# A change to a kernel

A Trainium2 kernel in raw Bass. Each change is traced through the code before it is run; then its result is given, and at the end why.

## The inputs

The reference program's inputs, by name, type and shape:

~~~text
x: float32 [128, 64, 128]
ctx_1024: float32 [128, 64, 128]
L0_attn_Wq: float32 [128, 1024]
L0_attn_bq: float32 [1024]
L0_attn_Wk: float32 [128, 1024]
L0_attn_bk: float32 [1024]
L0_attn_Wv: float32 [128, 1024]
L0_attn_bv: float32 [1024]
L0_attn_Wproj: float32 [1024, 128]
L0_attn_bproj: float32 [128]
L0_attn_wq_feat: float32 [64, 32]
L0_attn_wk_feat: float32 [64, 32]
L0_xattn_Wq: float32 [128, 128]
L0_xattn_bq: float32 [128]
L0_xattn_Wk: float32 [128, 128]
L0_xattn_bk: float32 [128]
L0_xattn_Wv: float32 [128, 128]
L0_xattn_bv: float32 [128]
L0_xattn_Wo: float32 [128, 128]
L0_xattn_bo: float32 [128]
L0_ffn_W_fc: float32 [512, 128]
L0_ffn_ln_w: float32 [512]
L0_ffn_ln_b: float32 [512]
L0_ffn_W_proj: float32 [128, 512]
~~~

## The kernel

This version passes the check below. Parts that the changes do not touch are left out, as marked.

~~~python
import numpy as np
import concourse.bass as bass
from concourse import mybir
from contextlib import ExitStack
NB = 128
T = 64
# ... lines 7 to 14 stand in the diff
    def wait_ge(self, sem, value):
        if self.value.get(sem.name, 0) < value:
# ... lines 17 to 33 stand in the diff
            (0.45, "flip", 0), (1.33, None, 0), (0.9, "qproj", 0), (1.50, None, 0), (0.1, "qspread", 0), (3.00, None, 0)]
    part += [(0.2, "qblock", j) for j in range(4)]
    return part + [(1.50, None, 0)] + [(0.3, "score", b) for b in range(8)] + [(1.00, None, 0)]
def parts_b2():
    part = [(0.1, "rows", 0), (2.69, None, 0)] + [(0.4, "prob", i) for i in range(4)]
# ... lines 39 to 54 left out
def parts_c():
    part = [(0.5, "flip3", 0), (0.80, None, 0), (1.9, "up", 0), (1.00, None, 0), (0.1, "stat", 0), (0.37, None, 0)]
# ... lines 57 to 61 left out
def plan():
    at = []
    def place(start, rank, s, part):
        whole, before = sum(c for c, _, _ in part), 0.0
# ... lines 66 to 71 left out
    for s in range(NG):
# ... lines 73 to 76 left out
        if s == 0:
            late = [("mh", i) for i in range(4)] + [("biasA", 0), ("bias2", 0), ("nbeta", 0), ("gam", 0), ("bias3", 0)]
# ... lines 79 to 87 left out
def decoder_kernel(nc, a, out):
    F32, F16, BF = mybir.dt.float32, mybir.dt.float16, mybir.dt.bfloat16
    ALU, ACT, AX = mybir.AluOpType, mybir.ActivationFunctionType, mybir.AxisListType
    SM = 8.0 ** -0.5
    two = range(2)
    with ExitStack() as ctx:
        def sb(name, cols, dt=F32, parts=128):
            return ctx.enter_context(nc.sbuf_tensor(name, [parts, cols], dt))
        def sem(name):
            return ctx.enter_context(nc.semaphore("s_" + name))
        PLAN = plan()
        bank = [ctx.enter_context(nc.psum_tensor(f"bank{i}", [128, 512], F32)) for i in range(8)]
        full = [sem(f"bank{i}_full") for i in range(8)]
        empty = [sem(f"bank{i}_empty") for i in range(8)]
        uses = {}
# ... lines 103 to 105 left out
        def filled(name, s, t=0):
            b, n = uses[name, s, t]
            return full[b], n
        def emptied(name, s, t=0):
            b, n = uses[name, s, t]
            return empty[b], n
        Qblk, PT, kp = [sb(f"Qblk{i}", 8192, F16) for i in two], [sb(f"PT{i}", 1024) for i in two], sb("kp", 2048)
        late = [Qblk[n][:, 2048 * i:2048 * i + 2048].bitcast(F32) for n in two for i in range(4)]
        both = Qblk[0][:, :].bitcast(F32)
        xs, xT, cxT = [sb(f"xs{i}", 512) for i in two], sb("xT", 512), [sb(f"cxT{i}", 512) for i in two]
# ... lines 116 to 137 stand in the diff
        Vblk = [sb(f"Vblk{i}", 2048) for i in two]
        mx, Mrow = [sb(f"mx{i}", 64) for i in two], [sb(f"Mrow{i}", 128, F16, 64) for i in two]
        OT = [sb(f"OT{i}", 256) for i in two]
        rs, cn, cT = [sb(f"rs{i}", 32, F32, 64) for i in two], [sb(f"cn{i}", 256, F32, 64) for i in two], [sb(f"cT{i}", 128) for i in two]
# ... lines 142 to 149 left out
        s_first, s_rest, s_xT = sem("first_weights"), sem("rest_weights"), sem("xT_loaded")
        s_xs, s_cx = [sem(f"xs{i}_loaded") for i in two], [sem(f"cxT{i}_loaded") for i in two]
        s_kspread, s_qspread, s_mrow = [sem(f"Ks{i}_spread") for i in two], sem("Qs_spread"), [sem(f"M{i}_spread") for i in two]
        s_y = [sem(f"y{i}_stored") for i in two]
# ... lines 154 to 166 stand in the diff
            w = Passed(e)
            def start(name, s, t=0):
                b, n = uses[name, s, t]
                if n > 1:
                    w.wait_ge(empty[b], n - 1)
                return bank[b], full[b]
            def fold(name, W, f):
                bk, done = start(name, 0)
                w.wait_ge(s_first, FIRST)
                for c in range(8):
                    m = e.matmul(bk[:, tile(c, 64)], W[:, tile(c)], f[:, :], start=True, stop=True)
# ... lines 178 to 187 stand in the diff
                w.wait_ge(s_rest, REST)
                r0 = 64 * (c % 2)
                for k in range(4):
# ... lines 191 to 193 left out
            def acc(name, lhs, rhs, row, n):
# ... lines 195 to 197 left out
                else:
                    w.wait_ge(s_const, 1)
                for c in range(n):
                    m = e.matmul(bk[:, 0:128], lhs[:, tile(c)], rhs[:, tile(c)], start=(c == 0), stop=(c == n - 1 and row is None))
                if row is not None:
                    m = e.matmul(bk[:, 0:128], ones[0:1, 0:128], row[0:1, :], start=False, stop=True)
# ... lines 204 to 241 stand in the diff
                w.wait_ge(s_xs[s % 2], 16 * (s // 2 + 1))
                w.wait_ge(*emptied("k", s, t))
                e.matmul(bk[:, :], xs[s % 2][r0:r0 + 64, tile(t)], kp[r0:r0 + 64, tile(t, 512)], start=True, stop=True).then_inc(done, 1)
            def cmat(s, b):
                bk, done = start("c", s, b)
                if s == 0 and b == 0:
                    for i in range(4):
                        w.wait_ge(*emptied("mh", 0, i))
                w.wait_ge(*emptied("g", s, b))
                for hh in range(H):
                    g_, j = hh // 4, hh % 4
                    m = e.matmul(bk[32 * j:32 * j + 32, tile(g_)], GT[b % 3][:, tile(hh, 32)], Mh[:, tile(hh)], start=True, stop=True)
# ... lines 254 to 272 stand in the diff
                for t in range(4):
                    w.wait_ge(s_ln["1"], 4 * s + t + 1)
                    m = e.transpose(bk[:, tile(t)], x1[s % 2][:, tile(t)], ident[:, :])
                m.then_inc(done, 1)
            def kproj(s):
                bk, done = start("kproj", s)
                w.wait_ge(s_rest, REST)
                w.wait_ge(s_cx[s % 2], 16 * (s // 2 + 1))
                e.matmul(bk[:, :], xWk[:, :], cxT[s % 2][:, :], start=True, stop=True).then_inc(done, 1)
            def qproj(s):
                bk, done = start("qproj", s)
                w.wait_ge(*emptied("flip", s))
                e.matmul(bk[:, :], xWq[:, :], x1T[:, :], start=True, stop=True).then_inc(done, 1)
            def vproj(s):
# ... lines 287 to 290 left out
            def score(s, b):
# ... lines 292 to 300 left out
            def rows(s):
# ... lines 302 to 304 left out
            def prob(s, i):
# ... lines 306 to 308 left out
                for gg in range(2):
                    g_ = 2 * hf + gg
# ... lines 311 to 315 left out
            def pv(s, t):
# ... lines 317 to 321 left out
                for hh in range(H):
                    g_, j = hh // 4, hh % 4
                    m = e.matmul(bk[32 * j:32 * j + 32, tile(g_, 64)], V4[s % 2][:, t * 16 + hh, :], PT[t % 2][:, tile(hh, 64)], start=True, stop=True)
                m.then_inc(done, 1)
            def unflip(s, t):
# ... lines 327 to 331 left out
            def reflip(s, t):
# ... lines 333 to 337 left out
            def proj(s, t):
# ... lines 339 to 341 left out
            def flip3(s):
# ... lines 343 to 347 left out
            def up(s, t):
# ... lines 349 to 353 left out
            def turn(s, t):
# ... lines 355 to 360 left out
            def down(s, t):
                bk, done = start("down", s, t)
                w.wait_ge(*emptied("turn", s, t))
# ... lines 364 to 366 left out
            for name, s, t in PLAN:
# ... lines 368 to 377 left out
                elif name == "bias2":
                    acc("bias2", xbv, xWo, bo, 1)
                elif name == "nbeta":
                    acc("nbeta", bvblk, Wpj, None, 8)
                elif name == "gam":
# ... lines 383 to 392 stand in the diff
            def copy(name, s, t, dst, parts=128, cols=512, scale=1.0, shape=None):
                bk = bank[uses[name, s, t][0]][0:parts, 0:cols]
                w.wait_ge(*filled(name, s, t))
                src = bk if shape is None else bk.rearrange(shape, k=4)
                e.activation(dst, src, ACT.Copy, scale=scale).then_inc(emptied(name, s, t)[0], 1)
            def hi(name, dst):
                w.wait_ge(*filled(name, 0))
                e.activation(dst[:, :], bank[uses[name, 0, 0][0]][:, :], ACT.Copy).then_inc(s_hi, 1)
# ... lines 401 to 442 stand in the diff
                copy("flip", s, 0, x1T[:, :])
            def qkproj(s, name, n, bias):
                if s > 0 and n == 0:
# ... lines 446 to 449 left out
                e.activation(Qh[n][:, :], bank[uses[name, s, 0][0]][:, :], ACT.Identity, bias=bias[:, 0:1]).then_inc(s_qkhi, 1)
            def vproj(s):
                p = s % 2
                w.wait_ge(s_zero, ZEROS)
                if s > 1:
                    w.wait_ge(*filled("pv", s - 2, 3))
                w.wait_ge(*filled("vproj", s))
                b3 = bank[uses["vproj", s, 0][0]][:, :].rearrange("p (n c) -> p n c", c=8)
                e.activation(V4[p][0:64, :, 0:8], b3[0:64], ACT.Copy)
                e.activation(V4[p][64:128, :, 9:17], b3[64:128], ACT.Copy).then_inc(emptied("vproj", s)[0], 1)
            def rows(s):
# ... lines 461 to 463 left out
            def prob(s, i):
                t, hf = i // 2, i % 2
                if t >= 2:
                    w.wait_ge(*filled("pv", s, t - 2))
                elif s > 0:
                    w.wait_ge(*filled("pv", s - 1, t + 2))
# ... lines 470 to 473 left out
                e.activation(PT[t % 2][:, tile(hf, 512)], bank[uses["prob", s, i][0]][:, :], ACT.Exp, scale=SM).then_inc(emptied("prob", s, i)[0], 1)
            def reflip(s, t):
# ... lines 476 to 480 left out
            def flip3(s):
# ... lines 482 to 484 left out
                e.activation(x2h[:, :], bank[uses["flip3", s, 0][0]][:, :], ACT.Copy).then_inc(s_x2h, 1)
            def up(s, t):
                if s > 0:
                    w.wait_ge(s_gl, 4 * s - 3 + t)
                w.wait_ge(*filled("up", s, t))
                e.activation(g[t][:, :], bank[uses["up", s, t][0]][:, :], ACT.Gelu).then_inc(emptied("up", s, t)[0], 1)
            def centre(s, t):
                n = 4 * s + t
                w.wait_ge(s_gn, n + 1)
                if n > 1:
                    w.wait_ge(*filled("turn", (n - 2) // 4, (n - 2) % 4))
                e.activation(gh[t % 2][:, 0:512], g[t][:, :], ACT.Copy).then_inc(s_gh, 1)
            def turn(s, t):
                n = 4 * s + t
                if n > 1:
                    w.wait_ge(*filled("down", (n - 2) // 4, (n - 2) % 4))
                w.wait_ge(*filled("turn", s, t))
                b16 = bank[uses["turn", s, t][0]][:, :].bitcast(F16)
                e.activation(gT[t % 2][:, :], b16, ACT.Copy).then_inc(emptied("turn", s, t)[0], 1)
            for name, s, t in PLAN:
                if name == "wq":
                    hi("wq", Wqf[0])
                elif name == "wk":
                    hi("wk", Wkf[0])
                elif name == "mh":
                    mh(t)
# ... lines 511 to 525 stand in the diff
                    cmat(s, t)
        def dve_program(e):
            w = Passed(e)
# ... lines 529 to 556 stand in the diff
                for n, W in enumerate((Wfc, Wpr)):
                    e.tensor_reduce(colsum[:, n:n + 1], W[:, :], AX.X, ALU.add, apply_absolute_value=True).then_inc(s_rows, 2)
                w.wait_ge(*filled("gam", 0))
                e.tensor_scalar(hg[:, 0:2], bk[:, 0:2], 1.0 / 65536, 1e-6, ALU.mult, ALU.add).then_inc(emptied("gam", 0)[0], 1)
                w.wait_ge(*emptied("gam", 0))
                e.tensor_scalar(hg[:, 2:4], hg[:, 0:2], -0.5, None, ALU.mult).then_inc(s_prep, 1)
# ... lines 563 to 605 stand in the diff
                if s > 1:
                    w.wait_ge(*filled("flip", s - 2))
                    w.wait_ge(s_x1b, s - 1)
                w.wait_ge(*filled("o", s, t))
                e.tensor_tensor(x1[p][:, tile(t)], bank[uses["o", s, t][0]][:, 0:128], xb[:, tile(t)], ALU.add).then_inc(emptied("o", s, t)[0], 1)
# ... lines 611 to 620 left out
            def normalise(k, s, x, ready):
                stats(k, s, [x[:, tile(t)] for t in range(4)], ready)
                w.wait_ge(s_rstd[k], s + 1)
                for t in range(4):
                    e.tensor_scalar(x[:, tile(t)], x[:, tile(t)], mv[k][:, 2 * t:2 * t + 1], rstd[k][:, t:t + 1], ALU.subtract, ALU.mult).then_inc(s_ln[k], 1)
# ... lines 626 to 632 left out
            def qblock(s, j):
# ... lines 634 to 648 left out
            def score(s, b):
# ... lines 650 to 652 left out
                e.tensor_reduce(mx[s % 2][:, b:64:8], bank[uses["score", s, b][0]][:, :].rearrange("p (n k) -> p n k", k=64), AX.X, ALU.max).then_inc(emptied("score", s, b)[0], 1)
            def pv(s, t):
# ... lines 655 to 659 left out
                e.tensor_copy(OT[t % 2][:, :], bank[uses["pv", s, t][0]][:, 0:256]).then_inc(emptied("pv", s, t)[0], 1)
            def unflip(s, t):
                n = 4 * s + t + 1
                b3 = bank[uses["unflip", s, t][0]][0:64, :].rearrange("p (h c) -> p h c", c=32)
                r3 = rs[t % 2][:, :].rearrange("p (h c) -> p h c", c=2)
# ... lines 665 to 675 left out
            def proj(s, t):
# ... lines 677 to 682 left out
                e.tensor_tensor(x2[p][:, tile(t)], bank[uses["proj", s, t][0]][:, 0:128], x1b[s % 3][:, tile(t)], ALU.add).then_inc(emptied("proj", s, t)[0], 1)
            def flip3(s):
                if s > 0:
                    w.wait_ge(*filled("up", s - 1, 3))
                w.wait_ge(s_x2h, s + 1)
                e.tensor_tensor(x2l[:, :], bank[uses["flip3", s, 0][0]][:, :], x2h[:, :], ALU.subtract).then_inc(emptied("flip3", s)[0], 1)
            def stat(s):
                if s > 0:
                    w.wait_ge(*emptied("down", s - 1, 3))
                stats("4", s, [g[t][:, :] for t in range(4)], "up")
            def centre(s, t):
                w.wait_ge(s_mv["4"], 4 * s + 4)
                e.scalar_tensor_tensor(g[t][:, :], g[t][:, :], mv["4"][:, 2 * t:2 * t + 1], lnw[:, :], ALU.subtract, ALU.mult).then_inc(s_gn, 1)
            def down(s, t):
# ... lines 697 to 701 left out
                w.wait_ge(*filled("down", s, t))
                e.scalar_tensor_tensor(yo[p][:, tile(t)], bank[uses["down", s, t][0]][:, 0:128], rstd["4"][:, t:t + 1], x2b[p][:, tile(t)],
                                       ALU.mult, ALU.add).then_inc(emptied("down", s, t)[0], 1)
            constants_()
            nth = 0
            for name, s, t in PLAN:
                if name == "wq":
                    lo("wq", 1, Wqf)
# ... lines 710 to 716 stand in the diff
                    gmat(s, t)
                elif name == "c" and t % 2 == 1:
                    cmat(s, t)
                elif name == "kproj":
# ... lines 721 to 727 left out
                elif name == "norm2":
                    normalise("2", s, x2[s % 2], "proj")
                elif name == "norm3":
                    normalise("3", s, yo[s % 2], "down")
                elif name == "flip3":
# ... lines 733 to 740 stand in the diff
                for i in two:
                    n = 5 * i
                    w.wait_ge(s_zero, n)
                    e.memset(Vblk[i][:, :], 0.0).then_inc(s_zero, 1)
                    w.wait_ge(s_zero, n + 1)
                    e.memset(V4[i][0:64, :, 8:9], 1.0).then_inc(s_zero, 1)
                    w.wait_ge(s_zero, n + 2)
                    e.memset(V4[i][64:128, :, 17:18], 1.0).then_inc(s_zero, 1)
                    w.wait_ge(s_zero, n + 3)
                    e.memset(Ks[i][:, :], 0.0).then_inc(s_zero, 1)
                    w.wait_ge(s_zero, n + 4)
                    w.wait_ge(s_rest, REST)
                    e.tensor_scalar(Ks[i][:, :], Ks[i][:, :], kone[:, 0:1], 1.0, ALU.add, ALU.mult).then_inc(s_zero, 1)
                w.wait_ge(s_zero, 10)
                e.memset(Qs[:, :], 0.0).then_inc(s_zero, 1)
            def split(s):
                p = s % 2
                w.wait_ge(s_xT, 16 * (s + 1))
                if s > 1:
                    w.wait_ge(*filled("q", s - 2, 3))
                e.tensor_copy(xh[p][:, :], xT[:, :]).then_inc(s_xh, 1)
                w.wait_ge(s_xh, s + 1)
                e.tensor_tensor(xl[p][:, :], xT[:, :], xh[p][:, :], ALU.subtract).then_inc(s_xl, 1)
            def addbias(dst, src, bias):
                return e.tensor_tensor(dst[:, :].rearrange("p (t d) -> p t d", t=4), src[:, :].rearrange("p (t d) -> p t d", t=4),
                                       bias[:, :].unsqueeze(1).to_broadcast([128, 4, 128]), ALU.add)
            def xbias(s):
                w.wait_ge(s_xs[s % 2], 16 * (s // 2 + 1))
                w.wait_ge(*emptied("biasA", 0))
# ... lines 770 to 779 stand in the diff
                w.wait_ge(s_ve[k], s + 1)
                w.wait_ge(s_const, 2)
                e.tensor_tensor(rstd[k][:, :], ve[k][:, :], mhalf[:, :], ALU.pow).then_inc(s_rstd[k], 1)
            def norm1(s):
# ... lines 784 to 787 left out
                w.wait_ge(*emptied("bias2", 0))
                if s > 2:
                    w.wait_ge(*emptied("proj", s - 3, 3))
                addbias(x1b[s % 3], x1[s % 2], bias2).then_inc(s_x1b, 1)
            def norm2(s):
# ... lines 793 to 796 left out
                w.wait_ge(*emptied("bias3", 0))
                if s > 1:
                    w.wait_ge(*emptied("down", s - 2, 3))
                addbias(x2b[s % 2], x2[s % 2], bias3).then_inc(s_x2b, 1)
            def norm3(s):
# ... lines 802 to 804 left out
            def stat(s):
                if s > 0:
                    w.wait_ge(*emptied("down", s - 1, 3))
                root("4", s)
            def centre(s, t):
                n = 4 * s + t
                w.wait_ge(s_gh, n + 1)
                e.tensor_tensor(gh[t % 2][:, 512:1024], g[t][:, :], gh[t % 2][:, 0:512], ALU.subtract).then_inc(s_gl, 1)
# ... lines 813 to 822 stand in the diff
                e.dma_start(small1[:, :], a["small1"]).then_inc(s_first, 16)
                e.dma_start(both[:, 0:2048], a["WqkT"]).then_inc(s_first, 16)
                e.dma_start(xT[:, :], a["xT"][0]).then_inc(s_xT, 16)
            def weights_rest():
                e.dma_start(both[:, 2048:4096], a["Wvp"]).then_inc(s_rest, 16)
                e.dma_start(small2[:, :], a["small2"]).then_inc(s_rest, 16)
                e.dma_start(Qblk[1][:, 0:3072].bitcast(F32), a["Wff"]).then_inc(s_rest, 16)
                e.dma_start(PT[0][:, :], a["bvblk"]).then_inc(s_rest, 16)
                e.dma_start(PT[1][:, :], a["bvrep"]).then_inc(s_rest, 16)
                e.dma_start(row1[:, :], a["row1"]).then_inc(s_rest, 16)
            def loadx(s):
                p = s % 2
                if s > 1:
                    w.wait_ge(*filled("g", s - 2, 7))
                    w.wait_ge(s_xb, s - 1)
                e.dma_start(xs[p][:, :], a["x_nat"][s]).then_inc(s_xs[p], 16)
                if s > 0:
                    w.wait_ge(s_xl, s)
                    e.dma_start(xT[:, :], a["xT"][s]).then_inc(s_xT, 16)
            def loadc(s):
                p = s % 2
                if s > 1:
                    w.wait_ge(*filled("vproj", s - 2))
                e.dma_start(cxT[p][:, :], a["cxT"][s]).then_inc(s_cx[p], 16)
            def spread(n, dst, which, done):
                for j in range(4):
                    for rep, part in enumerate(which):
                        r0 = 32 * j + 8 * rep
# ... lines 851 to 864 left out
            def rows(s):
# ... lines 866 to 868 left out
                for j in range(4):
                    r0 = 32 * (j // 2)
                    e.dma_start(Qblk[p][32 * j + 24:32 * j + 25, :].rearrange("p (m j n) -> p m j n", j=4, n=64)[:, :, j, :],
                                Mrow[p][r0:r0 + 32, 64 * (j % 2):64 * (j % 2) + 64]).then_inc(s_mrow[p], 16)
            def norm3(s):
# ... lines 874 to 885 left out
        def _(e):
            sp_program(e)
        @block.gpsimd
        def _(e):
            pool_program(e)
        @block.scalar
        def _(e):
            act_program(e)
        @block.vector
        def _(e):
            dve_program(e)
        @block.tensor
        def _(e):
            pe_program(e)
def constants():
    f = np.float32
# ... lines 902 to 910 stand in the diff
    import concourse.bacc as bacc
    from concourse.bass_utils import run_bass_kernel_spmd as run
    w = {k: np.asarray(v) for k, v in inputs.items()}
    f = np.float32
    A = {}
# ... lines 916 to 920 left out
    c = constants()
    WT = {k: pairs(w[f"L0_attn_W{k}"].T) for k in "qkv"}
    feat = {}
# ... lines 924 to 937 stand in the diff
    xW = [w[f"L0_xattn_W{k}"].T.reshape(128, 4, 4, 8).transpose(0, 2, 3, 1).reshape(128, 128) for k in "qk"]
# ... lines 939 to 945 stand in the diff
    arrays, aps = {}, {}
    for name, v in A.items():
        v = np.ascontiguousarray(v)
# ... lines 949 to 955 left out
~~~

## The check

Each version is built for the chip and then run in the instruction-level simulator with its race detector on. The run must end, and the outputs must be finite and agree with the reference within bounds. A version can fail by a data race, a semaphore race, a deadlock, NaN or inf, wrong values, a read of memory that it has not written, or a refusal by the build. The simulator fills memory that was never written with NaN and refuses most reads of bytes that still belong to an earlier tile.

## Change 1, to the kernel above

~~~diff
--- before.py
+++ after.py
@@ -7,8 +7,8 @@
 D = 128
 NG = 16
 H = 16
-SMALL1 = (0, 64, 128, 136, 144, 272)
-SMALL2 = (0, 128, 640, 768, 896, 1024, 1152, 1280, 1281, 1282, 1286, 1290, 1291)
+SMALL1 = (0, 64, 128, 136, 144, 176)
+SMALL2 = (0, 128, 640, 768, 896, 1024, 1152, 1280, 1281, 1282, 1286, 1294, 1295, 1423)
 class Passed:
     def __init__(self, e):
         self.e, self.value = e, {}
@@ -17,17 +17,17 @@
             self.e.wait_ge(sem, value)
             self.value[sem.name] = value
 PHASE = {"a": 0.0, "b1": 0.87, "b2": 1.82, "c": 2.94}
-BANKED = "k q D g c r dt o flip kproj vproj qproj score rows prob pv unflip reflip proj flip3 up turn down wq wk wb mh biasA bias2 nbeta gam bias3".split()
+BANKED = "k q ks kst dT bc g c o flip kproj vproj qproj score rows prob pv unflip reflip proj flip3 up turn down wq wk wb mh biasA bias2 nbeta gam bias3".split()
+ORDER_A = "k0 k1 k2 g0 g1 k3 c0 ks q0 c1 g2 g3 q1 xb kst c2 q2 c3 q3 g4 g5 c4 dT c5 g6 g7 c6 bc0 bc1 c7 bc2 bc3 . o0 o1 o2 o3"
 def parts_a():
-    cost = {"k": 0.7, "q": 0.9, "D": 0.9, "g": 0.9, "c": 1.2, "r": 0.5, "o": 1.2}
+    cost = {"k": 0.65, "q": 0.65, "ks": 0.6, "kst": 0.5, "dT": 1.0, "bc": 0.3, "g": 0.55, "c": 1.05, "o": 1.0, "xb": 0.1}
     part = []
-    for step in "k0 k1 k2 k3 q0 D0 g0 q1 D1 xb g1 c0 q2 D2 g2 c1 q3 D3 g3 c2 r0 g4 r1 c3 dt r2 g5 o0 c4 r3 g6 c5 o1 g7 c6 o2 c7 .. o3".split():
-        if step == "..":
-            part.append((1.20, None, 0))
-        elif step in ("xb", "dt"):
-            part.append((0.1, step, 0))
+    for step in ORDER_A.split():
+        if step == ".":
+            part.append((1.0, None, 0))
         else:
-            part.append((cost[step[0]], step[0], int(step[1])))
+            name = step.rstrip("0123456789")
+            part.append((cost[name], name, int(step[len(name):] or 0)))
     return part + [(0.5, "norm1", 0)]
 def parts_b1():
     part = [(0.9, "kproj", 0), (0.9, "vproj", 0), (0.50, None, 0), (0.1, "kspread", 0), (1.35, None, 0),
@@ -116,22 +116,22 @@
         small1, small2, row1 = sb("small1", SMALL1[-1]), sb("small2", SMALL2[-1]), sb("row1", 256, F32, 1)
         WqT, WkT, WvT, Wpj = late[0:4]
         Wfc, Wpr, lnb = late[4][:, 0:512], late[4][:, 512:1024], late[5][:, 0:512]
-        tmp, tpr, brow = late[5][:, 512:1024], late[6][:, 0:512], [late[6][0:1, 512:1024], late[7][0:1, 0:512], late[7][0:1, 512:1024]]
+        tmp, tpr = late[5][:, 512:1024], late[6][:, 0:512]
         bvblk, bvrep = PT
         bpj, bo = row1[0:1, 0:128], row1[0:1, 128:256]
-        fq, fk, bqT, bkT, ones2 = [small1[:, SMALL1[i]:SMALL1[i + 1]] for i in range(5)]
-        ident, lnw, xWq, xWk, xWv, xWo, xbv, xbq, xbk, jm, tmask, kone = [small2[:, SMALL2[i]:SMALL2[i + 1]] for i in range(12)]
+        fq, fk, bqT, bkT, ind = [small1[:, SMALL1[i]:SMALL1[i + 1]] for i in range(5)]
+        ident, lnw, xWq, xWk, xWv, xWo, xbv, xbq, xbk, jm, bm, kone, spr = [small2[:, SMALL2[i]:SMALL2[i + 1]] for i in range(13)]
         ones, mhalf = sb("ones", 128), sb("mhalf", 4)
         Mh = sb("Mh", 2048)
         Wqf, Wkf = [(sb(f"W{k}fh", 512, F16), sb(f"W{k}fl", 512, F16)) for k in "qk"]
-        onesb, qbias = sb("onesb", 128, BF), sb("qbias", 512, BF)
-        nbeta, biasA, bias2, bias3 = sb("nbeta", 512), sb("biasA", 128), sb("bias2", 128), sb("bias3", 128)
+        qb = sb("qb", 4)
+        nbeta, biasA, bias2, bias3 = sb("nbeta", 128), sb("biasA", 128), sb("bias2", 128), sb("bias3", 128)
         tfc, tpj, identh = sb("tfc", 512, F16), sb("tpj", 512, F16), sb("identh", 128, F16)
         colsum, hg = sb("colsum", 2), sb("hg", 4)
         xh, xl = [sb(f"xh{i}", 512, F16) for i in two], [sb(f"xl{i}", 512, F16) for i in two]
-        qn, prod, qT = [sb(f"qn{i}", 512) for i in range(4)], sb("prod", 512), sb("qT", 2048)
-        dsum, Dv, DT, xb = sb("dsum", 64), sb("Dv", 128), sb("DT", 128), sb("xb", 512)
-        GT, Cb = [sb(f"GT{i}", 512) for i in range(3)], [sb(f"Cb{i}", 512) for i in range(4)]
+        qT, xb = sb("qT", 2048), sb("xb", 512)
+        KS, KSz, De, Dv, Dblk = sb("KS", 512), sb("KSz", 1056), sb("De", 64), sb("Dv", 64), sb("Dblk", 512)
+        GT, Cb = [sb(f"GT{i}", 512) for i in range(3)], [sb(f"Cb{i}", 512) for i in range(8)]
         x1, x1b, x1T = [sb(f"x1{i}", 512) for i in two], [sb(f"x1b{i}", 512) for i in range(3)], sb("x1T", 512)
         Qh, Ql = [sb(f"Qh{i}", 512, F16) for i in two], [sb(f"Ql{i}", 512, F16) for i in two]
         Qs, Ks = sb("Qs", 2048, F16), [sb(f"Ks{i}", 2048, F16) for i in two]
@@ -154,13 +154,14 @@
         s_const, s_zero = sem("constants"), sem("zeros")
         s_hi, s_rows, s_prep = sem("prep_hi"), sem("prep_rows"), sem("prep_ternary")
         s_xh, s_xl = sem("xh"), sem("xl")
-        s_prod, s_dsum, s_deps, s_Dv, s_qn, s_xb = sem("prod"), sem("dsum"), sem("dsum_eps"), sem("Dv"), sem("qn"), sem("xb")
+        s_De, s_Dv, s_Dblk, s_xb = sem("D_eps"), sem("Dv"), sem("Dblk"), sem("xb")
         s_x1b, s_x2b = sem("x1b"), sem("x2b")
         s_qkhi, s_qblk, s_rs, s_cn = sem("QK_hi"), sem("Qblk"), sem("rs"), sem("cn")
         s_x2h, s_gn, s_gh, s_gl = sem("x2h"), sem("g_centred"), sem("g_hi"), sem("g_lo")
         s_st, s_mv, s_ve, s_rstd, s_ln = [{k: sem(f"ln{k}_{n}") for k in "1234"} for n in ("stats", "mean", "var_eps", "rstd", "done")]
         FIRST, REST, ZEROS = 32, 96, 11
-        kb, qb, Db, rb, gb, cb, ob = "k", "q", "D", "r", "g", "c", "o"
+        K4 = KSz[:, 0:1024].rearrange("p (b g c) -> p b g c", b=8, g=4)
+        Kown = KSz[:, :].rearrange("p (b r) -> p b r", b=8)[:, :, 0:128].rearrange("p b (g c) -> p g b c", g=4)[:, :, :, 0:4]
         def tile(t, w=128):
             return slice(t * w, t * w + w)
         def pe_program(e):
@@ -178,10 +179,10 @@
                 m.then_inc(done, 1)
             def fold_bias():
                 bk, done = start("wb", 0)
-                for c in range(8):
-                    o = bk[0:1, tile(c, 64)]
-                    e.matmul(o, bqT[:, c:c + 1], fq[:, :], start=True, stop=False)
-                    m = e.matmul(o, bkT[:, c:c + 1], fk[:, :], start=False, stop=True)
+                for half in two:
+                    o = bk[64 * half:64 * half + 64, 0:4]
+                    e.matmul(o, fq[:, :], bqT[:, half::2], start=True, stop=False)
+                    m = e.matmul(o, fk[:, :], bkT[:, half::2], start=False, stop=True)
                 m.then_inc(done, 1)
             def mh(c):
                 bk, done = start("mh", 0, c)
@@ -204,38 +205,49 @@
                 m.then_inc(done, 1)
             def gam():
                 bk, done = start("gam", 0)
-                w.wait_ge(s_rows, 10)
+                w.wait_ge(s_rows, 4)
                 e.matmul(bk[:, 0:2], ones[:, :], colsum[:, :], start=True, stop=True).then_inc(done, 1)
-            def logits(bk, s, t, W, stop):
-                e.matmul(bk[:, :], xh[s % 2][:, tile(t)], W[0][:, :], start=True, stop=False)
-                e.matmul(bk[:, :], xh[s % 2][:, tile(t)], W[1][:, :], start=False, stop=False)
-                return e.matmul(bk[:, :], xl[s % 2][:, tile(t)], W[0][:, :], start=False, stop=stop)
             def kexp(s, t):
                 bk, done = start("k", s, t)
                 w.wait_ge(s_xl, s + 1)
                 w.wait_ge(*emptied("wq", 0))
                 w.wait_ge(*emptied("wk", 0))
-                logits(bk, s, t, Wkf, True).then_inc(done, 1)
-            def qexp(s, t):
-                bk, done = start("q", s, t)
-                w.wait_ge(*emptied("wb", 0))
-                w.wait_ge(s_const, 3)
-                logits(bk, s, t, Wqf, False)
-                e.matmul(bk[:, :], onesb[:, :], qbias[:, :], start=False, stop=True).then_inc(done, 1)
-            def ksum(s, t):
-                bk, done = start("D", s, t)
-                w.wait_ge(*emptied("k", s, t))
-                e.matmul(bk[:, :], ones2[:, :], kp[:, tile(t, 512)], start=True, stop=True).then_inc(done, 1)
-            def qturn(s, t):
-                bk, done = start("r", s, t)
-                w.wait_ge(s_qn, 4 * s + t + 1)
+                e.matmul(bk[:, :], xh[s % 2][:, tile(t)], Wkf[0][:, :], start=True, stop=False)
+                e.matmul(bk[:, :], xh[s % 2][:, tile(t)], Wkf[1][:, :], start=False, stop=False)
+                e.matmul(bk[:, :], xl[s % 2][:, tile(t)], Wkf[0][:, :], start=False, stop=True).then_inc(done, 1)
+            def qexp(s, g_):
+                bk, done = start("q", s, g_)
+                w.wait_ge(s_xl, s + 1)
+                e.matmul(bk[:, :], Wqf[0][:, tile(g_)], xh[s % 2][:, :], start=True, stop=False)
+                e.matmul(bk[:, :], Wqf[0][:, tile(g_)], xl[s % 2][:, :], start=False, stop=False)
+                e.matmul(bk[:, :], Wqf[1][:, tile(g_)], xh[s % 2][:, :], start=False, stop=True).then_inc(done, 1)
+            def ksum(s):
+                bk, done = start("ks", s)
+                for t in range(4):
+                    w.wait_ge(*emptied("k", s, t))
+                for t in range(4):
+                    m = e.matmul(bk[32 * t:32 * t + 32, :], ind[:, :], kp[:, tile(t, 512)], start=True, stop=True)
+                m.then_inc(done, 1)
+            def ksum_turn(s):
+                bk, done = start("kst", s)
+                w.wait_ge(*emptied("ks", s))
                 for g_ in range(4):
-                    m = e.transpose(bk[:, tile(g_)], qn[t][:, tile(g_)], ident[:, :])
-                m.then_inc(done, 1)
-            def dturn(s):
-                bk, done = start("dt", s)
-                w.wait_ge(s_Dv, 4 * s + 4)
-                e.transpose(bk[:, 0:128], Dv[:, :], ident[:, :]).then_inc(done, 1)
+                    m = e.transpose(bk[:, tile(g_)], KS[:, tile(g_)], ident[:, :])
+                m.then_inc(done, 1)
+            def denom(s):
+                bk, done = start("dT", s)
+                w.wait_ge(*emptied("kst", s))
+                for g_ in range(4):
+                    w.wait_ge(*emptied("q", s, g_))
+                for b in range(8):
+                    for g_ in range(4):
+                        m = e.matmul(bk[32 * g_:32 * g_ + 32, 0:64], K4[:, b, g_, :], qT[:, g_ * 512 + b * 64:g_ * 512 + b * 64 + 64],
+                                     start=(b == 0), stop=(b == 7))
+                m.then_inc(done, 1)
+            def broadcast(s, g_):
+                bk, done = start("bc", s, g_)
+                w.wait_ge(s_Dblk, s + 1)
+                e.matmul(bk[:, :], spr[32 * g_:32 * g_ + 32, :], Dblk[32 * g_:32 * g_ + 32, :], start=True, stop=True).then_inc(done, 1)
             def gmat(s, b):
                 t, r0 = b // 2, 64 * (b % 2)
                 bk, done = start("g", s, b)
@@ -254,19 +266,20 @@
                 m.then_inc(done, 1)
             def outp(s, t):
                 bk, done = start("o", s, t)
-                w.wait_ge(*emptied("dt", s))
+                w.wait_ge(s_Dblk, s + 1)
                 if s == 0:
                     w.wait_ge(*emptied("nbeta", 0))
-                w.wait_ge(*emptied("r", s, t))
+                for g_ in range(4):
+                    w.wait_ge(*emptied("bc", s, g_))
                 w.wait_ge(*emptied("c", s, 2 * t))
                 w.wait_ge(*emptied("c", s, 2 * t + 1))
                 for bb in range(2):
-                    e.matmul(bk[64 * bb:64 * bb + 64, 0:128], DT[:, 64 * bb:64 * bb + 64], nbeta[:, tile(t)], start=True, stop=False)
+                    e.matmul(bk[64 * bb:64 * bb + 64, 0:128], Dblk[:, tile(2 * t + bb, 64)], nbeta[:, :], start=True, stop=False)
                 for g_ in range(4):
                     for bb in range(2):
                         b = 2 * t + bb
                         m = e.matmul(bk[64 * bb:64 * bb + 64, 0:128], qT[:, g_ * 512 + b * 64:g_ * 512 + b * 64 + 64],
-                                     Cb[b % 4][:, tile(g_)], start=False, stop=(g_ == 3))
+                                     Cb[b][:, tile(g_)], start=False, stop=(g_ == 3))
                 m.then_inc(done, 1)
             def flip(s):
                 bk, done = start("flip", s)
@@ -383,10 +396,10 @@
                     gam()
                 elif name == "bias3":
                     acc("bias3", lnb, tpr, None, 4)
-                elif name in ("dt", "flip", "kproj", "qproj", "vproj", "rows", "flip3"):
-                    {"dt": dturn, "flip": flip, "kproj": kproj, "qproj": qproj, "vproj": vproj, "rows": rows, "flip3": flip3}[name](s)
+                elif name in ("ks", "kst", "dT", "flip", "kproj", "qproj", "vproj", "rows", "flip3"):
+                    {"ks": ksum, "kst": ksum_turn, "dT": denom, "flip": flip, "kproj": kproj, "qproj": qproj, "vproj": vproj, "rows": rows, "flip3": flip3}[name](s)
                 elif name in BANKED:
-                    {"k": kexp, "q": qexp, "D": ksum, "g": gmat, "c": cmat, "r": qturn, "o": outp, "score": score, "prob": prob, "pv": pv,
+                    {"k": kexp, "q": qexp, "bc": broadcast, "g": gmat, "c": cmat, "o": outp, "score": score, "prob": prob, "pv": pv,
                      "unflip": unflip, "reflip": reflip, "proj": proj, "up": up, "turn": turn, "down": down}[name](s, t)
         def act_program(e):
             w = Passed(e)
@@ -401,42 +414,33 @@
             def mh(c):
                 o = Mh[:, :].rearrange("p (c k a n) -> p c k a n", c=2, k=4, a=2)[:, c // 2, :, c % 2, :]
                 copy("mh", 0, c, o, shape="p (k n) -> p k n")
-            def nbeta_(_):
-                bk = bank[uses["nbeta", 0, 0][0]]
-                w.wait_ge(*filled("nbeta", 0))
-                for t in range(4):
-                    m = e.activation(nbeta[:, tile(t)], bk[:, 0:128], ACT.Copy, scale=tmask[:, t:t + 1])
-                m.then_inc(emptied("nbeta", 0)[0], 1)
+            def nbeta_():
+                copy("nbeta", 0, 0, nbeta[:, :], cols=128, scale=-1e-6)
             def kexp(s, t):
                 if s > 0:
                     w.wait_ge(*filled("g", s - 1, 7))
                 w.wait_ge(*filled("k", s, t))
                 e.activation(kp[:, tile(t, 512)], bank[uses["k", s, t][0]][:, :], ACT.Exp).then_inc(emptied("k", s, t)[0], 1)
-            def qexp(s, t):
-                if s > 0:
-                    w.wait_ge(*filled("r", s - 1, t))
-                w.wait_ge(*filled("q", s, t))
-                e.activation(qn[t][:, :], bank[uses["q", s, t][0]][:, :], ACT.Exp).then_inc(emptied("q", s, t)[0], 1)
-            def qturn(s, t):
+            def qexp(s, g_):
+                w.wait_ge(*emptied("wb", 0))
                 if s > 0:
                     w.wait_ge(*filled("o", s - 1, 3))
-                copy("r", s, t, qT[:, :].rearrange("p (g n) -> p g n", g=4)[:, :, tile(t)], shape="p (k n) -> p k n")
-            def dturn(s):
-                if s > 0:
-                    w.wait_ge(*filled("o", s - 1, 3))
-                copy("dt", s, 0, DT[:, :], cols=128)
+                w.wait_ge(*filled("q", s, g_))
+                e.activation(qT[:, tile(g_, 512)], bank[uses["q", s, g_][0]][:, :], ACT.Exp, bias=qb[:, g_:g_ + 1]).then_inc(emptied("q", s, g_)[0], 1)
+            def ksum(s):
+                if s > 0:
+                    w.wait_ge(*filled("kst", s - 1))
+                copy("ks", s, 0, KS[:, :])
             def gmat(s, b):
                 if b >= 3:
                     w.wait_ge(*filled("c", s, b - 3))
                 elif s > 0:
-                    w.wait_ge(*filled("c", s - 1, 6 + b if b < 2 else 5))
+                    w.wait_ge(*filled("c", s - 1, (6, 7, 5)[b]))
                 copy("g", s, b, GT[b % 3][:, :])
             def cmat(s, b):
-                if b >= 4:
-                    w.wait_ge(*filled("o", s, b // 2 - 2))
-                elif s > 0:
-                    w.wait_ge(*filled("o", s - 1, b // 2 + 2))
-                copy("c", s, b, Cb[b % 4][:, :])
+                if s > 0:
+                    w.wait_ge(*filled("o", s - 1, b // 2))
+                copy("c", s, b, Cb[b][:, :])
             def flip(s):
                 if s > 0:
                     w.wait_ge(*filled("qproj", s - 1))
@@ -511,15 +515,15 @@
                 elif name in ("biasA", "bias2", "bias3"):
                     copy(name, 0, 0, {"biasA": biasA, "bias2": bias2, "bias3": bias3}[name][:, :], cols=128)
                 elif name == "nbeta":
-                    nbeta_(0)
+                    nbeta_()
                 elif name == "kproj":
                     qkproj(s, "kproj", 1, xbk)
                 elif name == "qproj":
                     qkproj(s, "qproj", 0, xbq)
-                elif name in ("dt", "flip", "vproj", "rows", "flip3"):
-                    {"dt": dturn, "flip": flip, "vproj": vproj, "rows": rows, "flip3": flip3}[name](s)
-                elif name in ("k", "q", "r", "prob", "reflip", "up", "centre", "turn"):
-                    {"k": kexp, "q": qexp, "r": qturn, "prob": prob, "reflip": reflip, "up": up, "centre": centre, "turn": turn}[name](s, t)
+                elif name in ("ks", "flip", "vproj", "rows", "flip3"):
+                    {"ks": ksum, "flip": flip, "vproj": vproj, "rows": rows, "flip3": flip3}[name](s)
+                elif name in ("k", "q", "prob", "reflip", "up", "centre", "turn"):
+                    {"k": kexp, "q": qexp, "prob": prob, "reflip": reflip, "up": up, "centre": centre, "turn": turn}[name](s, t)
                 elif name == "g" and t % 2 == 1:
                     gmat(s, t)
                 elif name == "c" and t % 2 == 0:
@@ -529,28 +533,13 @@
             def constants_():
                 e.memset(ones[:, :], 1.0).then_inc(s_const, 1)
                 e.memset(mhalf[:, :], -0.5).then_inc(s_const, 1)
-                e.memset(onesb[:, :], 1.0).then_inc(s_const, 1)
-                e.memset(qbias[:, :], 0.0).then_inc(s_const, 1)
-                e.memset(Dv[:, :], 0.0).then_inc(s_const, 1)
+                e.memset(KSz[:, :], 0.0).then_inc(s_const, 1)
             def lo(name, n, dst):
                 w.wait_ge(s_hi, n)
                 e.tensor_tensor(dst[1][:, :], bank[uses[name, 0, 0][0]][:, :], dst[0][:, :], ALU.subtract).then_inc(emptied(name, 0)[0], 1)
-            def bias_rows():
-                rest = [bank[uses["wb", 0, 0][0]][0:1, :], brow[0], brow[1]]
-                w.wait_ge(s_const, 4)
+            def bias_cols():
                 w.wait_ge(*filled("wb", 0))
-                for n in range(3):
-                    o = qbias[32 * n:32 * n + 1, :]
-                    if n > 0:
-                        w.wait_ge(s_rows, 3 * n)
-                    m = e.tensor_copy(o, rest[n])
-                    if n < 2:
-                        m.then_inc(s_rows, 1)
-                        w.wait_ge(s_rows, 3 * n + 1)
-                        e.tensor_copy(brow[2], o).then_inc(s_rows, 1)
-                        w.wait_ge(s_rows, 3 * n + 2)
-                        e.tensor_tensor(rest[n + 1], rest[n], brow[2], ALU.subtract).then_inc(s_rows, 1)
-                m.then_inc(emptied("wb", 0)[0], 1)
+                e.tensor_copy(qb[:, :], bank[uses["wb", 0, 0][0]][:, 0:4]).then_inc(emptied("wb", 0)[0], 1)
             def gam():
                 bk = bank[uses["gam", 0, 0][0]]
                 w.wait_ge(s_rest, REST)
@@ -563,43 +552,51 @@
                 w.wait_ge(s_prep, 1)
                 e.tensor_scalar(hg[:, 0:2], hg[:, 0:2], 0.5, None, ALU.mult).then_inc(s_rows, 1)
                 for n, (W, dst) in enumerate(((Wfc, tfc), (Wpr, tpr))):
-                    w.wait_ge(s_rows, 11 + n)
+                    w.wait_ge(s_rows, 5 + n)
                     e.tensor_scalar(tmp[:, :], W[:, :], hg[:, 2 + n:3 + n], None, ALU.is_lt).then_inc(s_prep, 1 + n)
                     w.wait_ge(s_prep, 2 + 2 * n)
                     e.scalar_tensor_tensor(dst[:, :], W[:, :], hg[:, n:n + 1], tmp[:, :], ALU.is_gt, ALU.subtract).then_inc(s_rows, 1)
-                w.wait_ge(s_rows, 13)
+                w.wait_ge(s_rows, 7)
                 e.tensor_copy(tpj[:, :], tpr[:, :]).then_inc(s_prep, 1)
                 e.tensor_copy(identh[:, :], ident[:, :]).then_inc(s_prep, 1)
-            def ksum(s, t):
-                n, cols = 4 * s + t + 1, slice(t * 16, t * 16 + 16)
-                w.wait_ge(*emptied("q", s, t))
-                w.wait_ge(*filled("D", s, t))
-                w.wait_ge(s_dsum, n - 1)
-                e.tensor_tensor(prod[:, :], qn[t][:, :], bank[uses["D", s, t][0]][:, :], ALU.mult).then_inc(emptied("D", s, t)[0], 1)
-                w.wait_ge(*emptied("D", s, t))
-                e.tensor_reduce(dsum[:, cols], prod[:, :].rearrange("p (h f) -> p h f", f=32), AX.X, ALU.add).then_inc(s_dsum, 1)
-                w.wait_ge(s_dsum, n)
-                e.tensor_scalar(dsum[:, cols], dsum[:, cols], 1e-6, None, ALU.add).then_inc(s_deps, 1)
-                w.wait_ge(s_deps, n)
-                w.wait_ge(s_const, 5)
-                if s > 0:
-                    w.wait_ge(*filled("dt", s - 1))
-                    w.wait_ge(s_qn, 4 * s)
-                e.reciprocal(Dv[:, cols], dsum[:, cols]).then_inc(s_Dv, 1)
+            def ksum_turn(s):
+                bk = bank[uses["kst", s, 0][0]]
+                w.wait_ge(s_const, 3)
+                w.wait_ge(s_rest, REST)
+                if s > 0:
+                    w.wait_ge(*filled("dT", s - 1))
+                w.wait_ge(*filled("kst", s))
+                for t in range(4):
+                    src = bk[:, :].rearrange("p (g c) -> p g c", g=4)[:, :, 32 * t:32 * t + 2].unsqueeze(3).to_broadcast([128, 4, 2, 4])
+                    own = jm[:, :].unsqueeze(1).unsqueeze(1).to_broadcast([128, 4, 2, 4])
+                    m = e.tensor_tensor(Kown[:, :, 2 * t:2 * t + 2, :], src, own, ALU.mult)
+                m.then_inc(emptied("kst", s)[0], 1)
+            def denom(s):
+                if s > 0:
+                    w.wait_ge(s_Dv, s)
+                w.wait_ge(*filled("dT", s))
+                e.tensor_scalar(De[:, :], bank[uses["dT", s, 0][0]][:, 0:64], 1e-6, None, ALU.add).then_inc(emptied("dT", s)[0], 1)
+                w.wait_ge(*emptied("dT", s))
+                if s > 0:
+                    w.wait_ge(s_Dblk, s)
+                e.reciprocal(Dv[:, :], De[:, :]).then_inc(s_Dv, 1)
+            def broadcast(s, g_):
+                v = qT[:, tile(g_, 512)]
+                w.wait_ge(*emptied("q", s, g_))
+                w.wait_ge(*filled("bc", s, g_))
+                e.tensor_tensor(v, v, bank[uses["bc", s, g_][0]][:, :], ALU.mult).then_inc(emptied("bc", s, g_)[0], 1)
             def gmat(s, b):
                 if b >= 3:
                     w.wait_ge(*filled("c", s, b - 3))
                 elif s > 0:
-                    w.wait_ge(*filled("c", s - 1, 6 + b if b < 2 else 5))
+                    w.wait_ge(*filled("c", s - 1, (6, 7, 5)[b]))
                 w.wait_ge(*filled("g", s, b))
                 e.tensor_copy(GT[b % 3][:, :], bank[uses["g", s, b][0]][:, :]).then_inc(emptied("g", s, b)[0], 1)
             def cmat(s, b):
-                if b >= 4:
-                    w.wait_ge(*filled("o", s, b // 2 - 2))
-                elif s > 0:
-                    w.wait_ge(*filled("o", s - 1, b // 2 + 2))
+                if s > 0:
+                    w.wait_ge(*filled("o", s - 1, b // 2))
                 w.wait_ge(*filled("c", s, b))
-                e.tensor_copy(Cb[b % 4][:, :], bank[uses["c", s, b][0]][:, :]).then_inc(emptied("c", s, b)[0], 1)
+                e.tensor_copy(Cb[b][:, :], bank[uses["c", s, b][0]][:, :]).then_inc(emptied("c", s, b)[0], 1)
             def outp(s, t):
                 p = s % 2
                 w.wait_ge(s_xb, s + 1)
@@ -710,7 +707,7 @@
                 elif name == "wk":
                     lo("wk", 2, Wkf)
                 elif name == "wb":
-                    bias_rows()
+                    bias_cols()
                 elif name == "gam":
                     gam()
                 elif name == "g" and t % 2 == 0:
@@ -733,8 +730,10 @@
                     flip3(s)
                 elif name == "stat":
                     stat(s)
-                elif name in ("D", "o", "qblock", "score", "pv", "unflip", "proj", "centre", "down"):
-                    {"D": ksum, "o": outp, "qblock": qblock, "score": score, "pv": pv, "unflip": unflip, "proj": proj, "centre": centre, "down": down}[name](s, t)
+                elif name in ("kst", "dT"):
+                    {"kst": ksum_turn, "dT": denom}[name](s)
+                elif name in ("bc", "o", "qblock", "score", "pv", "unflip", "proj", "centre", "down"):
+                    {"bc": broadcast, "o": outp, "qblock": qblock, "score": score, "pv": pv, "unflip": unflip, "proj": proj, "centre": centre, "down": down}[name](s, t)
         def pool_program(e):
             w = Passed(e)
             def zeros():
@@ -770,10 +769,13 @@
                 if s > 0:
                     w.wait_ge(*emptied("o", s - 1, 3))
                 addbias(xb, xs[s % 2], biasA).then_inc(s_xb, 1)
-            def ksum(s, t):
-                w.wait_ge(s_Dv, 4 * s + t + 1)
-                v = qn[t][:, :].rearrange("p (h f) -> p h f", f=32)
-                e.tensor_tensor(v, v, Dv[:, t * 16:t * 16 + 16].unsqueeze(2).to_broadcast([128, 16, 32]), ALU.mult).then_inc(s_qn, 1)
+            def denom(s):
+                w.wait_ge(s_rest, REST)
+                w.wait_ge(s_Dv, s + 1)
+                if s > 0:
+                    w.wait_ge(*filled("o", s - 1, 3))
+                e.tensor_tensor(Dblk[:, :].rearrange("p (b n) -> p b n", b=8), Dv[:, :].unsqueeze(1).to_broadcast([128, 8, 64]),
+                                bm[:, :].unsqueeze(2).to_broadcast([128, 8, 64]), ALU.mult).then_inc(s_Dblk, 1)
             def root(k, s):
                 w.wait_ge(s_mv[k], 4 * s + 4)
                 e.tensor_scalar(ve[k][:, :], mv[k][:, 1::2], 1e-5, 1.0, ALU.add, ALU.mult).then_inc(s_ve[k], 1)
@@ -813,10 +815,10 @@
             for name, s, t in PLAN:
                 if name == "zeros":
                     zeros()
-                elif name in ("split", "xb", "norm1", "norm2", "norm3", "stat"):
-                    {"split": split, "xb": xbias, "norm1": norm1, "norm2": norm2, "norm3": norm3, "stat": stat}[name](s)
-                elif name in ("D", "centre"):
-                    {"D": ksum, "centre": centre}[name](s, t)
+                elif name in ("split", "xb", "dT", "norm1", "norm2", "norm3", "stat"):
+                    {"split": split, "dT": denom, "xb": xbias, "norm1": norm1, "norm2": norm2, "norm3": norm3, "stat": stat}[name](s)
+                elif name == "centre":
+                    centre(s, t)
         def sp_program(e):
             w = Passed(e)
             def weights_first():
@@ -902,9 +904,10 @@
     p = np.arange(128)
     c = {}
     c["ident"] = np.eye(128, dtype=f)
-    c["ones2"] = (p[:, None] // 64 == p[None, :] // 64).astype(f)
+    c["ind"] = (p[:, None] // 64 == np.arange(32)[None, :]).astype(f)
     c["jm"] = (p[:, None] // 32 == np.arange(4)[None, :]).astype(f)
-    c["tmask"] = np.where(p[:, None] // 16 == np.arange(4)[None, :], f(-1e-6), f(0))
+    c["bm"] = (p[:, None] % 32 // 4 == np.arange(8)[None, :]).astype(f)
+    c["spread"] = (p[:, None] % 4 == p[None, :] // 32).astype(f)
     c["kone"] = np.where(p % 32 == 24, f(128), f(0))[:, None]
     return c
 def kernel(**inputs):
@@ -924,14 +927,14 @@
     for k in "qk":
         feat[k] = np.zeros((128, 64), f)
         feat[k][0:64, 0:32] = feat[k][64:128, 32:64] = w[f"L0_attn_w{k}_feat"]
-    A["small1"] = np.concatenate([feat["q"], feat["k"], *[w[f"L0_attn_b{k}"].reshape(8, 128).T for k in "qk"], c["ones2"]], axis=1)
+    A["small1"] = np.concatenate([feat["q"], feat["k"], *[w[f"L0_attn_b{k}"].reshape(8, 128).T for k in "qk"], c["ind"]], axis=1)
     A["WqkT"] = np.concatenate([WT["q"], WT["k"]], axis=1)
     A["Wvp"] = np.concatenate([WT["v"], pairs(w["L0_attn_Wproj"])], axis=1)
     bv = w["L0_attn_bv"].reshape(8, 2, 64)
-    blk = np.zeros((2, 64, 8, 8, 16), f)
+    blk = np.zeros((2, 64, 8, 4, 8, 4), f)
     for i in range(8):
         for hp in range(2):
-            blk[hp, :, i, :, 2 * i + hp] = bv[i, hp][:, None]
+            blk[hp, :, i, i // 2, :, 2 * (i % 2) + hp] = bv[i, hp][:, None]
     A["bvblk"] = blk.reshape(128, 1024)
     A["bvrep"] = np.repeat(w["L0_attn_bv"].reshape(8, 128).T[:, :, None], 128, axis=2).reshape(128, 1024)
     A["row1"] = np.concatenate([w["L0_attn_bproj"], w["L0_xattn_bo"]])[None, :]
@@ -939,7 +942,7 @@
     xb = [w[f"L0_xattn_b{k}"].reshape(4, 4, 8).transpose(1, 2, 0).reshape(128, 1) for k in "qk"]
     A["small2"] = np.concatenate([
         c["ident"], np.repeat(w["L0_ffn_ln_w"][None, :], 128, axis=0), *xW, w["L0_xattn_Wv"].T, w["L0_xattn_Wo"].T,
-        np.repeat(w["L0_xattn_bv"][:, None], 128, axis=1), *xb, c["jm"], c["tmask"], c["kone"]], axis=1)
+        np.repeat(w["L0_xattn_bv"][:, None], 128, axis=1), *xb, c["jm"], c["bm"], c["kone"], c["spread"]], axis=1)
     A["Wff"] = np.concatenate([w["L0_ffn_W_fc"].T, w["L0_ffn_W_proj"].T.reshape(4, 128, 128).transpose(1, 0, 2).reshape(128, 512),
                                np.repeat(w["L0_ffn_ln_b"].reshape(4, 128).T[:, :, None], 128, axis=2).reshape(128, 512)], axis=1)
     nc = bacc.Bacc("TRN2", target_bir_lowering=False, num_devices=1)
~~~

### Trace

1. The hunks in order.
- `SMALL1` ends at 176 and `SMALL2` gets 14 bounds. `BANKED`, `ORDER_A` and the costs replace phase a's steps.
- Tensors: `brow`, `ones2`, `tmask`, `onesb`, `qbias`, `qn`, `prod`, `dsum`, `DT` go; `ind`, `bm`, `spr`, `qb`, `KS`, `KSz`, `De`, `Dblk` come; `nbeta` and `Dv` shrink; `Cb` grows to 8.
- Semaphores: `s_De`, `s_Dv`, `s_Dblk` replace the prod/dsum/qn set. `K4` and `Kown` are two views of `KSz`.
- PE: `fold_bias`, `gam`, `kexp`, `qexp`, `ksum`, `ksum_turn`, `denom`, `broadcast`, `outp`.
- ACT: `nbeta_`, `qexp`, `ksum`, `gmat`, `cmat`.
- DVE: constants, `bias_cols`, `s_rows` counts, `ksum_turn`, `denom`, `broadcast`, `gmat`, `cmat`.
- Pool: `denom`. Host: `ind`, `bm`, `spread`, and the layout of `bvblk`.

2. Constant layout. `small2` is 128+512+4·128+128+1+1+4+8+1+128 = 1423, bounds 1282, 1286, 1294, 1295, 1423 for jm, bm, kone, spr, the order of the host concat. `small1` is 64+64+8+8+32 = 176. Both agree.

3. Bias fold. Half 0 writes partitions 0-63, half 1 writes 64-127, columns 0:4. Chunk c = 2g+half holds heads 4g+2half+hp, and row 64half+32hp+f is 32j+f, column g. In `qexp`, `Wqf[0][:, tile(g_)]` gives row 32j+f for head 4g+j, so `qb[:, g_:g_+1]` is the matching bias. Each half's `start=True` clears only its own quadrants. DVE copies after `filled("wb", 0)`; ACT waits `emptied("wb", 0)`.

4. `qexp` operands: the PE has no wait for `wq` there. `ORDER_A` puts k0 first, and `kexp` waits `emptied` of wq and wk on the same engine. Products hi·hi, hi·lo and lo·hi remain. `split` reuses `xh` after `filled("q", s-2, 3)`; q3 follows k3, so it is still the last reader.

5. Key sums. `ksum` writes four quadrants of one bank, row 32t+m with m = 0, 1 the two batches and zeros above. It waits for all four k evacuations. Could k of the next s overwrite `kp` early? That ACT write waits `filled("g", s-1, 7)`, and ks precedes g7 on the PE, where matmuls complete in order. `KS` is rewritten after `filled("kst", s-1)`. The transpose reads `ident`; c0 comes before kst and waits for mh, whose code waits `s_rest`.

6. Is `Kown` consistent with `K4`? `Kown` address is 132b+32g+j = 128b+32g+(4b+j). `K4[:, b, g, :]` starts at 128b+32g, so the nonzero columns are 4b..4b+3. At b = 0, g = 0 they are 0..3; b = 3 gives 12..15; b = 7, g = 3 gives 924+96+3 = 1023, inside 1024. Everything else is zero from `memset(KSz)`, third increment of `s_const`, and DVE waits 3. The free shape is 4×2×4 for output and both inputs, three free dims; one input is PSUM and one SBUF. The Trainium skill describes the tensor_tensor layout as three 3-D patterns, and partitions are carried separately, so it fits. The next s waits `filled("dT", s-1)` before rewriting.

7. `denom` on PE interleaves four accumulation groups, b outer and g inner, in one bank. Does a second `start` erase the first? Per the PSUM page of the Trainium skill, the zero region is bank × written quadrants; `bk[32 * g_:32 * g_ + 32, 0:64]` is one quadrant each. For b = 0 all four start, b = 3 adds, b = 7 stops. Row 32g+4b+j receives the denominator of head 4g+j, batch b; all 128 rows are written.

8. Reciprocal chain. s = 0: `De` after filled dT, `Dv` after `emptied("dT")`, `s_Dv`=1, Pool writes `Dblk`, `s_Dblk`=1. For s = 1: `De` waits `s_Dv` 1, the `Dv` rewrite waits `s_Dblk` 1, and `Dblk` waits `filled("o", 0, 3)`. At s = 15 the values are 15, 15 and o of 14. One writer per semaphore. `bm` keeps p%32//4 = b; DVE and Pool both wait `s_rest` for their masks.

9. Broadcast. `spr[p, m]` selects p%4 = m//32, and (32g+4b+j)%4 = j, so row (j,f), column b·64+n gets Dv[32g+4b+j, n]. K = 32 at starts 0, 32, 64, 96 are legal row tiles. These different row tiles writing one bank with no wait or explicit drain between them would collide, but each `bc` takes its own bank use through `start`, waiting for that bank's emptying. DVE multiplies `qT` in place after `filled("bc")`; the denominators that read the raw `qT` are earlier matmuls. `outp` waits all four `emptied("bc")`. ACT rewrites `qT` only after `filled("o", s-1, 3)`.

10. Epsilon correction. `bvblk` column i·128+32g+4b+j, with g = i//2, j = 2(i%2)+hp, is head 2i+hp; eight chunks sum to nbeta rows independent of b. Scale -1e-6 matches the removed mask. `Dblk[:, tile(2t+bb, 64)]` selects the batch.

11. GT and Cb. g3 waits c0, g4 waits c1, g7 waits c4; in `ORDER_A` each precedes. Across s the tuple (6, 7, 5) names the last users of slots 0, 1, 2. `Cb[b]` waits `filled("o", s-1, b // 2)`, its only reader.

12. `s_rows`: two colsum increments of 2 give 4, hg 5, the ternaries 6 and 7; waits 4, 5, 6, 7 match. The six increments of `bias_rows` are gone. A stale count in `acc`'s omitted lines 195-197 or in `up` cannot be excluded.

13. Placement. c0 now stands at 3.7 of 26.9 instead of 8.3 of 35.5. `cmat` at s = 0 waits `emptied("mh", 0, i)`; if mh were placed after c0 the PE would block forever. Lines 79-87 decide this and are left out. Similarly xb on Pool waits biasA, and bc0 needs Pool; bc0 is late, near 0.71 of the phase, so that is easier than before. q0 at about 0.2 waits o3 of s-1 at 0.94, which holds unless phase a spans over 1.3 periods; b1 begins at 0.87.

14. Space. Net growth is 4196-3164 = 1032 fp32 columns (4128 B) less 1280 B for the bf16 pair: 2848 B. Visible tensors total about 181172 B. Omitted ones, sized by their uses (x2, x2b, x2h, x2l, g, gh, gT, yo, statistics), come to near 31360 B. That gives about 212530 against about 208 KiB. It fits narrowly, but the omitted declarations prevent a certain sum.

15. Weighing. No printed line gives a fault. The riskiest new access is the in-place rescale of `qT`, closed by `w.wait_ge(*filled("bc", s, g_))` behind the denominators in PE order. Residual risks are mh placement, then SBUF space, then a stale hidden count. The forecast is a pass.

Verdict before the run: it passes the check (chance of passing: 75 in 100).

### Result

The version passed the check. It also gave the right result on a Trainium2 chip.

## Why change 1 passed

A near version deadlocked:

~~~text
DeadlockException: Deadlock detected!
simulate(): machine quiescent with 19 timeline(s) still parked — deadlock:
  core 0 I-1448: parked on SemWait { wait: SyncWait { sync_type: semaphore, id: 101, ant_name: Some("s_bank1_full"), wait_mode: sem_ge_imm, wait_value: Some(3), wait_reg: None }, receive_overhead_ns: 8 }
  core 0 I-3169: parked on SemWait { wait: SyncWait { sync_type: semaphore, id: 100, ant_name: Some("s_bank0_full"), wait_mode: sem_ge_imm, wait_value: Some(3), wait_reg: None }, receive_overhead_ns: 7 }
[cut]
~~~

From that version to this one:

~~~diff
--- before.py
+++ after.py
@@ -206,5 +206,5 @@
             def gam():
                 bk, done = start("gam", 0)
-                w.wait_ge(s_rows, 10)
+                w.wait_ge(s_rows, 4)
                 e.matmul(bk[:, 0:2], ones[:, :], colsum[:, :], start=True, stop=True).then_inc(done, 1)
             def kexp(s, t):
@@ -553,9 +553,9 @@
                 e.tensor_scalar(hg[:, 0:2], hg[:, 0:2], 0.5, None, ALU.mult).then_inc(s_rows, 1)
                 for n, (W, dst) in enumerate(((Wfc, tfc), (Wpr, tpr))):
-                    w.wait_ge(s_rows, 11 + n)
+                    w.wait_ge(s_rows, 5 + n)
                     e.tensor_scalar(tmp[:, :], W[:, :], hg[:, 2 + n:3 + n], None, ALU.is_lt).then_inc(s_prep, 1 + n)
                     w.wait_ge(s_prep, 2 + 2 * n)
                     e.scalar_tensor_tensor(dst[:, :], W[:, :], hg[:, n:n + 1], tmp[:, :], ALU.is_gt, ALU.subtract).then_inc(s_rows, 1)
-                w.wait_ge(s_rows, 13)
+                w.wait_ge(s_rows, 7)
                 e.tensor_copy(tpj[:, :], tpr[:, :]).then_inc(s_prep, 1)
                 e.tensor_copy(identh[:, :], ident[:, :]).then_inc(s_prep, 1)
~~~

The removed `bias_rows` made six increments of `s_rows`, three for each of n = 0 and 1. Its successor `bias_cols` makes none, and every printed wait on that semaphore outside `bias_rows` had counted those six. The easiest break was therefore a stale count. The code of this version closes it. The two `tensor_reduce` instructions each do `.then_inc(s_rows, 2)`, which gives 4, and `gam` on the PE has `w.wait_ge(s_rows, 4)`. The scaling of `hg[:, 0:2]` gives 5. The ternary loop waits `5 + n`, and its outputs bring the count to 6 and 7, so `w.wait_ge(s_rows, 7)` is met.

The near version kept 10, `11 + n` and 13. There the PE waits for 10 while the count stands at 4. The next increment is behind the Vector engine's `w.wait_ge(*filled("gam", 0))`, which only that PE matmul can satisfy. That is a cycle, and even without it the total of 7 could not reach 10. The message reports timelines parked on `s_bank1_full` and `s_bank0_full` at value 3. These are likely the Vector wait for `gam` or other engines' waits behind the stalled PE; the message does not name the pair. Changing only the PE's wait would leave the Vector engine at 11 with the count at 5 (not run). The rule comes from the code: a `wait_ge` is met only if the increments before it reach its value.

The trace in hindsight. The forecast was right. Step 12 decided it: it recounted 4, 5, 6 and 7 and noted the six lost increments, which is exactly where the near version fails. Steps 12, 13 and 14 rested partly on left-out lines: a hidden `s_rows` wait, the placement of `mh` before c0, and the estimated 31360 B of unseen tensors. The pass settles that no hidden wait deadlocks, that the plan's placement works, and that the tensors fit. The visible total of 181172 B, the net growth of 2848 B and the phase sums 26.9 and 35.5 recount correctly. Step 7's quadrant argument for the four open groups agrees with the PSUM page, and the chip gave the right result.

To carry over. When a change removes instructions that increment a shared semaphore, recount every later absolute wait on it, on all engines, and check that no remaining increment stands behind the wait that it must satisfy.
